# A change to a kernel

A Trainium2 kernel in raw Bass. Each change is traced through the code before it is run; then its result is given, and at the end why.

## The inputs

The reference program's inputs, by name, type and shape:

~~~text
L0_attn_x: float32 [16, 512, 256]
L0_attn_Wq: float32 [512, 256]
L0_attn_Wkv_down: float32 [64, 256]
L0_attn_Wk_up: float32 [512, 64]
L0_attn_Wv_up: float32 [512, 64]
L0_attn_Wo: float32 [256, 512]
L0_ffn_w_gate: float32 [704, 256]
L0_ffn_w_up: float32 [704, 256]
L0_ffn_w_down: float32 [256, 704]
~~~

## The kernel

This version passes the check below. Parts that the changes do not touch are left out, as marked.

~~~python
from contextlib import ExitStack
import concourse.bass as bass
from concourse import mybir
ALU = mybir.AluOpType
ACT = mybir.ActivationFunctionType
AX = mybir.AxisListType
F32 = mybir.dt.float32
F32R = mybir.dt.float32r
U32 = mybir.dt.uint32
P = 128
BLOCK = 16
EXPONENT = 0x7F800000
MAGIC = 1.5 * 2.0 ** 22
# ... lines 14 to 20 stand in the diff
    def plus(self, d):
        return At(self.c + d, self.k, self.i)
    def over(self, n):
        return At(self.c // n, self.k // n, self.i)
    def times(self, n, d=0):
        return At(self.c * n + d, self.k * n, self.i)
    def value(self):
        return self.c if self.i is None else self.i * self.k + self.c
    def n(self, per=1, add=0):
        return self.times(per, add).value()
    def any(self, per=1, add=0):
        return self.i is not None or self.c * per + add > 0
    def within(self, n):
        return self.i is not None or 0 <= self.c < n
def transformer_layer(nc, x, Wq, Wkv_down, Wk_up, Wv_up, Wo, w_gate, w_up, w_down, out):
    B, T, D = x.shape
    R = Wkv_down.shape[0]
    HD = Wq.shape[0]
    DH = 64
    H = HD // DH
    I = w_gate.shape[0]
    PAIRS = H // 2
    CH = T // P
    KD = D // P
    HALF = I // 2
    IB = [(a, min(P, HALF - a)) for a in range(0, HALF, P)]
    NB = len(IB)
    SLOTS = B * H
    assert R == DH == 64 and H == 2 * CH and T == 512 and KD == 2 and HALF % BLOCK == 0 and NB == 3
    assert B % 2 == 0 and B >= 6
    with ExitStack() as ctx:
        def sb(name, shape, dt=F32):
            return ctx.enter_context(nc.sbuf_tensor(name, shape, dt))
        def sem(name):
            return ctx.enter_context(nc.semaphore(name))
        x_in = sb("x_in", [P, 2, CH, D])
        acc = sb("acc", [P, 2, CH, D])
        xn = sb("xn", [P, 2, D])
        xq = sb("xq", [P, 2, D])
        xt_hi = sb("xt_hi", [P, 2, 2 * KD, T], F32R)
        xt_lo = sb("xt_lo", [P, 2, 2 * KD, T], F32R)
# ... lines 62 to 68 stand in the diff
        raw = sb("raw", [P, 2, T])
        inv_b = sb("inv_b", [R, 2, T])
        on = sb("on", [P, T])
        on_hi = sb("on_hi", [P, PAIRS, T], F32R)
        on_lo = sb("on_lo", [P, PAIRS, T], F32R)
        hid = sb("hid", [P, 2, HALF])
# ... lines 75 to 86 stand in the diff
        wd_lo = sb("wd_lo", [P, 2, NB, D], F32R)
        wqk_hi = sb("wqk_hi", [P, KD, H * R], F32R)
        wqk_lo = sb("wqk_lo", [P, KD, H * R], F32R)
        wov_hi = sb("wov_hi", [P, PAIRS, D], F32R)
        wov_lo = sb("wov_lo", [P, PAIRS, D], F32R)
# ... lines 92 to 98 left out
        stats = sb("stats", [P, 2, 6])
        mean_var = sb("mean_var", [P, 2, 2])
        rstd = sb("rstd", [P, 2, 2])
        minus_half = sb("minus_half", [P, 1])
# ... lines 103 to 105 left out
        NR = -(-I // P)
        gate_w = pflat[:, 0:NR * D].rearrange("p (n d) -> p n d", d=D)
# ... lines 108 to 113 left out
        up_w = aflat[:, 0:NR * D].rearrange("p (n d) -> p n d", d=D)
# ... lines 115 to 123 left out
        m0, m1, m2 = psum("m0"), psum("m1"), psum("m2")
        x_loaded = [[sem(f"x_loaded{b}{c}") for c in range(CH)] for b in range(2)]
        w_loaded = sem("w_loaded")
        f_loaded = sem("f_loaded")
# ... lines 128 to 138 stand in the diff
        xt_psum = sem("xt_psum")
        xt_hi_done = sem("xt_hi_done")
        xt_lo_done = sem("xt_lo_done")
        lat_psum = sem("lat_psum")
        lat_hi_done = sem("lat_hi_done")
        lat_lo_done = sem("lat_lo_done")
# ... lines 145 to 148 left out
        q_hi_done = sem("q_hi_done")
        q_lo_done = sem("q_lo_done")
# ... lines 151 to 163 left out
        on_done = sem("on_done")
        on_hi_done = sem("on_hi_done")
        on_lo_done = sem("on_lo_done")
        gate_psum = sem("gate_psum")
        up_psum = sem("up_psum")
# ... lines 169 to 175 stand in the diff
        down_psum = sem("down_psum")
        down_taken = sem("down_taken")
        wov_psum = sem("wov_psum")
        out_done = sem("out_done")
        out_stored = [[sem(f"out_stored{b}{j}") for j in range(2)] for b in range(2)]
        def next_chunk(t):
            s = t.over(H)
            n = s.plus(1).times(CH, t.c % H)
            return n if t.c % H < CH and n.within(B * CH) else None
        def norm_chunk(t):
            return next_chunk(t.plus(1))
        def q_pair(t):
            m = t.plus(3).over(2)
            return m if t.c % 2 and m.within(B * PAIRS) else None
        def lat_seq(t):
            s = t.over(H).plus(1)
            return s if t.c % H == 4 and s.within(B) else None
# ... lines 193 to 195 left out
        def wov_half(t):
            s = t.over(H).plus(-1)
            m = s.times(2, t.c % H - 3)
            return m if t.c % H in (3, 4) and m.within(B * 2) else None
# ... lines 200 to 203 left out
        LEAD = [At(c) for c in range(-H - 1, 0)]
        TAIL = [At(SLOTS + c) for c in range(5)]
        def lead_slots(slot):
            for t in LEAD:
                slot(t)
# ... lines 209 to 218 left out
        def early_jobs():
            yield ("lat", None, P, KD * P, wl_hi[:, :, :].rearrange("p k c -> p (k c)"),
                   wl_lo[:, :, :].rearrange("p k c -> p (k c)"), 1.0)
            for k in range(KD):
                yield ("qk", k, P, H * R, wqk_hi[:, k, :], wqk_lo[:, k, :], DH ** -0.5)
            for m in range(0, PAIRS, 2):
                yield ("wo_t", m, P, 2 * D, wo_t[:, m:m + 2, :].rearrange("p a d -> p (a d)"), None, 1.0)
            for m in range(0, PAIRS, 2):
# ... lines 227 to 245 stand in the diff
        for n in range(KD):
            WQUANT += [(down_w[:, n, j * HALF:(j + 1) * HALF], P, HALF) for j in range(2)]
        block = ctx.enter_context(nc.Block())
# ... lines 249 to 254 stand in the diff
            for c in range(CH):
                load_x(At(0), c)
            full = (I // P) * P
            sp.dma_start(wq_w, Wq.rearrange("(n p) d -> p n d", p=P)).then_inc(w_loaded, 16)
# ... lines 259 to 262 left out
            for u in range(2):
                for dst, src in ((wk_bd, Wk_up), (wv_bd, Wv_up)):
                    sp.dma_start(dst[u * DH:(u + 1) * DH, :, u * R:(u + 1) * R],
                                 src.rearrange("(n u p) r -> u p n r", u=2, p=DH)[u]).then_inc(w_loaded, 16)
            for dst, src in ((gate_w, w_gate), (up_w, w_up)):
# ... lines 268 to 274 stand in the diff
                    sp.wait_ge(neg_done, u.n(1, 1))
                    sp.dma_start(q_lo[R:R + 1, u.c % H, :].bitcast(F32), neg_max[:, u.c % 2, :].bitcast(F32)).then_inc(neg_placed[u.c % 2], 16)
                u = t.plus(-3)
                if u.within(SLOTS):
                    sp.wait_ge(inv_stored, u.n(16, 16))
                    sp.dma_start(inv_b[:, u.c % 2, :], inv_rows[u.c % 2:u.c % 2 + 1, :].broadcast_to([R, T])).then_inc(inv_spread, 16)
                u = t.plus(-2)
                if u.within(SLOTS):
                    sp.wait_ge(raw_done, u.n(1, 1))
                    sp.dma_start(den[:, u.c % 2, :], raw[R:R + 1, u.c % 2, :]).then_inc(den_moved, 16)
                    sp.wait_ge(inv_done, u.n(1, 1))
                    sp.dma_start(inv_rows[u.c % 2].rearrange("(p j) -> p j", p=32), inv_den[:, u.c % 2, :]).then_inc(inv_stored, 16)
                m = wov_half(t)
                if m is not None:
                    s, j = m.over(2), m.c % 2
                    if t.i is None:
# ... lines 291 to 299 stand in the diff
                for j in range(2):
                    sp.wait_ge(out_stored[b][j], 16 * B // 2)
        @block.gpsimd
        def _(pool):
            pool.memset(pflat[:, NR * D + KD * I:NR * D + KD * I + 2 * PAIRS * P], 0.0).then_inc(zeroed, 1)
            pool.memset(ident[:, :], 0.0).then_inc(const_ready, 1)
            pool.memset(minus_half[:, :], -0.5).then_inc(const_ready, 1)
# ... lines 307 to 313 stand in the diff
                    pool.wait_ge(inv_spread, u.n(16, 16))
                    if m.any():
# ... lines 316 to 333 stand in the diff
        def _(act):
            def jobs(numbers):
                for n in numbers:
                    _, _, rows, cols, hi, _, factor = JOBS[n]
                    act.wait_ge(w_psum, n + 1)
                    act.activation(hi, WBANKS[n % 4][0:rows, 0:cols], ACT.Copy, scale=factor).then_inc(w_hi_done, 1)
            def slot(t):
                def exp(kc):
                    if t.within(SLOTS):
                        act.wait_ge(st_psum, t.n(CH, kc + 1))
                        if t.any(CH, kc + 1 - 2 * CH):
                            act.wait_ge(pv_done, t.n(CH, kc + 1 - 2 * CH))
# ... lines 346 to 362 stand in the diff
                    act.activation(lat[:, s.c % 2, :], m1[:, :], ACT.Copy).then_inc(lat_hi_done, 1)
                    act.activation(lat1[0:R, s.c % 2, :], m1[0:R, :], ACT.Copy).then_inc(lat_hi_done, 1)
                m = q_pair(t)
                if m is not None:
                    act.wait_ge(q_psum, m.n(1, 1))
                    if m.any(2 * CH, 2 * CH - CH * H):
                        act.wait_ge(st_psum, m.n(2 * CH, 2 * CH - CH * H))
                    for u in range(2):
# ... lines 371 to 376 stand in the diff
                    act.wait_ge(xt_psum, n.n(1, 1))
                    act.activation(xt_hi[:, b, :, c * P:(c + 1) * P], m2[:, :].rearrange("p (k q) -> p k q", k=2 * KD),
                                   ACT.Copy).then_inc(xt_hi_done, 1)
                s = ltok_seq(t)
# ... lines 381 to 393 left out
                    act.activation(on_hi[:, m.c % PAIRS, :], on[:, :], ACT.Copy).then_inc(on_hi_done, 1)
                u = t.plus(-1)
                if u.within(SLOTS):
                    act.wait_ge(pv_done, u.n(CH, CH))
# ... lines 398 to 436 stand in the diff
                    if lo is not None:
                        dve.wait_ge(w_hi_done, n + 1)
                        dve.scalar_tensor_tensor(lo, WBANKS[n % 4][0:rows, 0:cols], factor, hi.bitcast(F32),
                                                 ALU.mult, ALU.subtract).then_inc(w_lo_done, 1)
            def max_rows(t, qc):
                u = t.plus(2)
                if u.within(SLOTS):
# ... lines 444 to 449 stand in the diff
                    if u.over(2).any(16):
                        dve.wait_ge(neg_placed[u.c % 2], u.over(2).n(16))
                    dve.tensor_scalar(neg_max[:, u.c % 2, :], m2[0:CH, 0:P], -1.0, None, ALU.mult).then_inc(neg_done, 1)
                if t.within(SLOTS):
                    h = hid[:, t.c % 2, :]
                    dve.wait_ge(tanh_done, t.n(1, 1))
                    dve.scalar_tensor_tensor(h, h, 1.0, m0[:, 0:HALF], ALU.add, ALU.mult).then_inc(silu_done, 1)
# ... lines 457 to 469 stand in the diff
                    s, c, j = u.over(H), u.c % H // 2, u.c % 2
# ... lines 471 to 478 stand in the diff
                            dve.wait_ge(out_stored[s.c % 2][c // 2], s.over(2).n(16))
# ... lines 480 to 490 stand in the diff
                    a = acc[:, s.c % 2, 2 * j:2 * j + 2, :].rearrange("p c d -> p (c d)")
# ... lines 492 to 515 stand in the diff
                    dve.tensor_tensor(lat_tok[:, s.c % 2, :, 0:R], m2[:, :].rearrange("p (c r) -> p c r", c=CH)[:, :, 0:R],
                                      lat_part[:, :, :], ALU.add).then_inc(ltok_done, 1)
                u = t.plus(-2)
                if u.within(SLOTS):
                    dve.wait_ge(den_moved, u.n(16, 16))
# ... lines 521 to 556 stand in the diff
            def limbs(dst, terms):
                ms = [m for lh, ll, rh, rl in terms for m in ((lh, rh), (lh, rl), (ll, rh))]
# ... lines 559 to 568 stand in the diff
                    if kind == "gu":
                        w, k, a, rows = index
                        for r in range(0, rows, P):
                            m = min(P, rows - r)
                            last = pe.transpose(bank[:, r:r + m], w[0:m, a + r // P, k * P:(k + 1) * P], ident[0:m, 0:m])
                    elif kind == "down":
                        a, w = index
                        for k in range(KD):
                            last = pe.transpose(bank[0:w, k * P:(k + 1) * P], down_w[:, k, a:a + w], ident[:, :])
                    elif kind == "lat":
                        for k in range(KD):
                            last = pe.transpose(bank[:, k * P:(k + 1) * P], latw[:, k * P:(k + 1) * P], ident[:, :])
# ... lines 581 to 604 left out
            def m2_free(t):
                if next_chunk(t) is not None:
                    pe.wait_ge(xt_hi_done, next_chunk(t).n(1, 1))
                    pe.wait_ge(xt_lo_done, next_chunk(t).n(1, 1))
# ... lines 609 to 619 stand in the diff
                u = t.plus(2)
                if u.within(SLOTS):
                    s, m = u.over(H), u.over(2)
# ... lines 623 to 630 left out
            def attend(t, kc):
                if t.within(SLOTS):
                    s, h = t.over(H), t.c % H
                    if kc == 0:
                        pe.wait_ge(q_lo_done, t.n(1, 1))
                        pe.wait_ge(neg_placed[t.c % 2], t.over(2).n(16, 16))
                    if t.any(CH, kc - 1):
                        pe.wait_ge(exp_done, t.n(CH, kc - 1))
                    keys = slice(kc * P, (kc + 1) * P)
                    pe.matmul(st[kc % 2][:, :], lat[:, s.c % 2, keys], q_hi[:, h, :], start=True, stop=False)
                    pe.matmul(st[kc % 2][:, :], lat1[:, s.c % 2, keys], q_lo[:, h, :], start=False, stop=True).then_inc(st_psum, 1)
                u = t.plus(-1)
                if u.within(SLOTS):
                    s = u.over(H)
                    if kc == 0:
                        if u.any():
                            pe.wait_ge(raw_done, u.n())
                        pe.wait_ge(ltok_done, s.n(1, 1))
                    pe.wait_ge(exp_done, u.n(CH, kc + 1))
                    pe.matmul(po[:, :], lat_tok[:, s.c % 2, kc, :], probs[:, u.c % 2, kc, :],
                              start=(kc == 0), stop=(kc == CH - 1)).then_inc(pv_done, 1)
            def slot(t):
                if t.within(SLOTS):
                    s, c, j = t.over(H), t.c % H // 2, t.c % 2
# ... lines 655 to 662 stand in the diff
                        cols = slice(off + j * HALF, off + (j + 1) * HALF)
                        limbs(dst[:, 0:HALF], [(xt_hi[:, b, KD + k, tok], xt_lo[:, b, KD + k, tok], wgu_hi[:, k, cols],
                                                wgu_lo[:, k, cols]) for k in range(KD)]).then_inc(done, 1)
                u = t.plus(1)
                if u.within(SLOTS):
                    m2_free(t.plus(-1))
                    pe.wait_ge(mx_taken, u.n(CH, CH))
                    pe.transpose(m2[0:CH, 0:P], row_max[:, u.c % 2, :], ident[:, :]).then_inc(mt_psum, 1)
# ... lines 671 to 683 stand in the diff
                attend(t, 1)
                query_scores(t, 2)
                query_scores(t, 3)
                if u.within(SLOTS):
                    if t.within(SLOTS):
                        pe.wait_ge(silu_done, t.n(1, 1))
                    else:
                        if u.any():
                            pe.wait_ge(down_taken, u.n())
                    pe.wait_ge(ht_lo_done, u.n(1, 1))
# ... lines 694 to 714 stand in the diff
                        pe.wait_ge(hid_done, t.n(1, 1))
                    else:
                        m1_free(t.plus(-1))
                        m1_free(t.plus(-2))
                if s is not None:
                    b = s.c % 2
                    pe.wait_ge(xt_lo_done, s.n(CH, CH))
                    limbs(m1[:, :], [(wl_hi[:, k, :], wl_lo[:, k, :], xt_hi[:, b, k, :], xt_lo[:, b, k, :])
                                     for k in range(KD)]).then_inc(lat_psum, 1)
                m = q_pair(t)
                if m is not None:
# ... lines 726 to 746 stand in the diff
                                                src[:, n.c % 2, k * P:(k + 1) * P], ident[:, :])
                    last.then_inc(xt_psum, 1)
                if s is not None:
                    pe.wait_ge(lat_lo_done, s.n(1, 1))
                    for c in range(CH):
                        last = pe.transpose(m2[:, c * P:(c + 1) * P], lat[:, s.c % 2, c * P:(c + 1) * P].bitcast(F32), ident[:, :])
# ... lines 753 to 764 stand in the diff
_INS = ['L0_attn_x', 'L0_attn_Wq', 'L0_attn_Wkv_down', 'L0_attn_Wk_up', 'L0_attn_Wv_up', 'L0_attn_Wo',
        'L0_ffn_w_gate', 'L0_ffn_w_up', 'L0_ffn_w_down']
def kernel(**inputs):
# ... lines 768 to 777 left out
    shape = inputs['L0_attn_x'].shape
# ... lines 779 to 781 left out
~~~

## The check

Each version is built for the chip and then run in the instruction-level simulator with its race detector on. The run must end, and the outputs must be finite and agree with the reference within bounds. A version can fail by a data race, a semaphore race, a deadlock, NaN or inf, wrong values, a read of memory that it has not written, or a refusal by the build. The simulator fills memory that was never written with NaN and refuses most reads of bytes that still belong to an earlier tile.

## Change 1, to the kernel above

~~~diff
--- before.py
+++ after.py
@@ -14,7 +14,8 @@
 LEAST_SCALE = 1e-12
 SHRINK = 1.0 + 2.0 ** -22
 LN_EPS = 1e-5
-QUANT_STEPS = 10
+SCALE_STEPS = 4
+ROUND_STEPS = 4
 class At:
     def __init__(self, c, k=0, i=None):
         self.c, self.k, self.i = c, k, i
@@ -62,7 +63,6 @@
         lat = sb("lat", [P, 2, T], F32R)
         lat1 = sb("lat1", [R + 1, 2, T], F32R)
         lat_tok = sb("lat_tok", [P, 2, CH, P])
-        lat_part = sb("lat_part", [P, CH, R])
         q_hi = sb("q_hi", [P, H, T], F32R)
         q_lo = sb("q_lo", [R + 1, H, T], F32R)
         probs = sb("probs", [P, 2, CH, T])
@@ -75,12 +75,12 @@
         hq = sb("hq", [P, 2, NB * P])
         ht_hi = sb("ht_hi", [P, 2, NB, P], F32R)
         ht_lo = sb("ht_lo", [P, 2, NB, P], F32R)
-        qa = sb("qa", [P, HALF])
-        qe = sb("qe", [P, HALF])
-        amax = sb("amax", [P, HALF // BLOCK])
-        scale = sb("scale", [P, HALF // BLOCK])
-        scale_up = sb("scale_up", [P, HALF // BLOCK])
-        inv_scale = sb("inv_scale", [P, HALF // BLOCK])
+        h_norm = sb("h_norm", [P, HALF])
+        x_norm = sb("x_norm", [P, D])
+        lat_part = x_norm[:, :].rearrange("p (c r) -> p c r", c=CH)
+        NBH, NBX = HALF // BLOCK, D // BLOCK
+        h_small = sb("h_small", [P, 2, 4, NBH])
+        x_small = sb("x_small", [P, 2, 4, NBX])
         wgu_hi = sb("wgu_hi", [P, KD, 2 * I], F32R)
         wgu_lo = sb("wgu_lo", [P, KD, 2 * I], F32R)
         wd_hi = sb("wd_hi", [P, 2, NB, D], F32R)
@@ -128,11 +128,17 @@
         ones_ready = sem("ones_ready")
         const_ready = sem("const_ready")
         zeroed = sem("zeroed")
-        w_step = sem("w_step")
+        w_scales = sem("w_scales")
+        w_norm_done = sem("w_norm_done")
+        w_round = sem("w_round")
+        wq_done = sem("wq_done")
         w_psum = sem("w_psum")
         w_hi_done = sem("w_hi_done")
         w_lo_done = sem("w_lo_done")
-        x_step = sem("x_step")
+        x_scales = sem("x_scales")
+        x_norm_done = sem("x_norm_done")
+        x_round = sem("x_round")
+        xq_done = sem("xq_done")
         stats_step = sem("stats_step")
         rstd_step = sem("rstd_step")
         xn_done = sem("xn_done")
@@ -169,7 +175,10 @@
         tanh_done = sem("tanh_done")
         silu_done = sem("silu_done")
         hid_done = sem("hid_done")
-        h_step = sem("h_step")
+        h_scales = sem("h_scales")
+        h_norm_done = sem("h_norm_done")
+        h_round = sem("h_round")
+        hq_done = sem("hq_done")
         ht_psum = sem("ht_psum")
         ht_hi_done = sem("ht_hi_done")
         ht_lo_done = sem("ht_lo_done")
@@ -227,19 +236,28 @@
                 yield ("ov", m, P, 2 * D, wov_hi[:, m:m + 2, :].rearrange("p a d -> p (a d)"),
                        wov_lo[:, m:m + 2, :].rearrange("p a d -> p (a d)"), 1.0)
         def late_jobs():
-            for k in range(KD):
-                for w, off in ((gate_w, 0), (up_w, I)):
-                    for n in range(0, NR, 4):
+            for w, off in ((gate_w, 0), (up_w, I)):
+                for n in range(0, NR, 4):
+                    for k in range(KD):
                         rows = min(4 * P, I - n * P)
                         a = off + n * P
                         yield ("gu", (w, k, n, rows), P, rows, wgu_hi[:, k, a:a + rows], wgu_lo[:, k, a:a + rows], 1.0)
             for j in range(2):
                 for n, (a, w) in enumerate(IB):
                     yield ("down", (j * HALF + a, w), w, D, wd_hi[0:w, j, n, :], wd_lo[0:w, j, n, :], 0.5)
+        def w_set(n):
+            return h_norm if n % 2 == 0 else on
         EARLY = list(early_jobs())
         JOBS = EARLY + list(late_jobs())
         WBANKS = [st[0], st[1], po, m0]
         LOWS = [sum(job[5] is not None for job in JOBS[:n]) for n in range(len(JOBS) + 1)]
+        def lead_work(t):
+            i = t.c + H + 1
+            quants = (min(2 * i, len(WQUANT)), min(2 * i + 2, len(WQUANT)))
+            ends = [0, 0, 0, 0, 1, 1, 1, 1, 1]
+            late = [0, 0, 0, 0, 4, 6, 8, 8, len(JOBS) - len(EARLY)]
+            last = [ends[n] * len(EARLY) + late[n] * ends[n] for n in range(H + 1)]
+            return range(*quants), range(last[i - 1] if i else 0, last[i])
         WQUANT = []
         for w in (gate_w, up_w):
             WQUANT += [(w[:, n, :], min(P, I - n * P), D) for n in range(NR)]
@@ -249,6 +267,8 @@
         @block.sync
         def _(sp):
             def load_x(s, c):
+                if s.i is None and s.c == 1 and c == 0:
+                    sp.wait_ge(w_psum, len(EARLY))
                 if s.i is None and s.c >= 2:
                     sp.wait_ge(down_taken, s.plus(-2).n(H, 2 * c + 1))
                 sp.dma_start(x_in[:, s.c % 2, c, :], x[s.value(), c * P:(c + 1) * P, :]).then_inc(x_loaded[s.c % 2][c], 16)
@@ -268,7 +288,6 @@
                 sp.dma_start(dst[:, 0:I // P, :], src[0:full, :].rearrange("(n p) d -> p n d", p=P)).then_inc(f_loaded, 16)
                 sp.dma_start(dst[0:I - full, I // P, :], src[full:I, :]).then_inc(f_loaded, 16)
             sp.dma_start(down_w, w_down.rearrange("(n p) i -> p n i", p=P)).then_inc(f_loaded, 16)
-            sp.wait_ge(w_psum, len(EARLY))
             def slot(t):
                 u = t.plus(1)
                 if u.within(SLOTS):
@@ -291,9 +310,9 @@
                         sp.wait_ge(out_done, m.n(1, 1))
                     sp.dma_start(out[s.value(), j * 2 * P:(j + 1) * 2 * P, :].rearrange("(c p) d -> p c d", p=P),
                                  acc[:, s.c % 2, 2 * j:2 * j + 2, :]).then_inc(out_stored[s.c % 2][j], 16)
-                s = t.over(H).plus(2)
-                if t.c % 2 and s.plus(-1).within(B - 1):
-                    load_x(s, t.c % H // 2)
+                s = t.plus(-2).over(H).plus(2)
+                if t.c % 2 == 0 and s.plus(-1).within(B - 1):
+                    load_x(s, (t.c - 2) % H // 2)
             lead_slots(slot)
             all_slots(sp, slot)
             for b in range(2):
@@ -307,7 +326,23 @@
             pool.wait_ge(const_ready, 2)
             pool.affine_select(out=ident[:, :], in_=ident[:, :], compare_op=ALU.not_equal, fill=1.0,
                                base=0, pattern=[[-1, P]], channel_multiplier=1).then_inc(const_ready, 1)
+            def blocks(ap):
+                return ap.rearrange("p (b e) -> p b e", e=BLOCK)
+            def times_blocks(dst, src, per_block):
+                rows, cols = src.shape
+                return pool.tensor_tensor(blocks(dst), blocks(src),
+                                          per_block.unsqueeze(2).broadcast_to([rows, cols // BLOCK, BLOCK]), ALU.mult)
             def slot(t):
+                if t.within(SLOTS):
+                    if t.any():
+                        pool.wait_ge(hq_done, t.n())
+                    pool.wait_ge(h_scales, t.n(SCALE_STEPS, SCALE_STEPS))
+                    times_blocks(h_norm[:, :], hid[:, t.c % 2, :], h_small[:, t.c % 2, 3, :]).then_inc(h_norm_done, 1)
+                n = norm_chunk(t)
+                if n is not None:
+                    pool.wait_ge(stats_step, n.n(4, 4))
+                    pool.tensor_tensor(rstd[:, n.c % 2, 1:2], rstd[:, n.c % 2, 0:1], minus_half[:, :],
+                                       ALU.pow).then_inc(rstd_step, 1)
                 u = t.plus(-3)
                 if u.within(SLOTS):
                     v, m = u.c % 2, u.over(2)
@@ -316,18 +351,47 @@
                         pool.wait_ge(on_hi_done, m.n())
                     if m.any():
                         pool.wait_ge(on_lo_done, m.n())
+                    if v and t.within(SLOTS):
+                        pool.wait_ge(h_norm_done, t.n(1, 1))
+                    elif v:
+                        pool.wait_ge(hq_done, SLOTS)
+                    if v and n is not None:
+                        pool.wait_ge(rstd_step, n.n(1, 1))
                     pool.tensor_tensor(on[v * R:(v + 1) * R, :], raw[0:R, v, :], inv_b[:, v, :], ALU.mult).then_inc(on_done, 1)
                     if v:
-                        pool.wait_ge(on_hi_done, m.n(1, 1))
-                        if m.over(PAIRS).any(2):
-                            pool.wait_ge(wov_psum, m.over(PAIRS).n(2))
-                        pool.tensor_tensor(on_lo[:, m.c % PAIRS, :], on[:, :], on_hi[:, m.c % PAIRS, :].bitcast(F32),
-                                           ALU.subtract).then_inc(on_lo_done, 1)
-                n = norm_chunk(t)
+                        pool.wait_ge(on_done, u.n(1, 1))
                 if n is not None:
-                    pool.wait_ge(stats_step, n.n(4, 4))
-                    pool.tensor_tensor(rstd[:, n.c % 2, 1:2], rstd[:, n.c % 2, 0:1], minus_half[:, :],
-                                       ALU.pow).then_inc(rstd_step, 1)
+                    if n.any():
+                        pool.wait_ge(xq_done, n.n())
+                    pool.wait_ge(x_scales, n.n(SCALE_STEPS, SCALE_STEPS))
+                    times_blocks(x_norm[:, :], xn[:, n.c % 2, :], x_small[:, n.c % 2, 3, :]).then_inc(x_norm_done, 1)
+                if t.within(SLOTS):
+                    pool.wait_ge(h_round, t.n(ROUND_STEPS, ROUND_STEPS))
+                    if t.any(1, -1):
+                        pool.wait_ge(ht_psum, t.n(1, -1))
+                    times_blocks(hq[:, t.c % 2, 0:HALF], h_norm[:, :], h_small[:, t.c % 2, 1, :]).then_inc(hq_done, 1)
+                if u.within(SLOTS) and u.c % 2:
+                    m = u.over(2)
+                    pool.wait_ge(on_hi_done, m.n(1, 1))
+                    if m.over(PAIRS).any(2):
+                        pool.wait_ge(wov_psum, m.over(PAIRS).n(2))
+                    pool.tensor_tensor(on_lo[:, m.c % PAIRS, :], on[:, :], on_hi[:, m.c % PAIRS, :].bitcast(F32),
+                                       ALU.subtract).then_inc(on_lo_done, 1)
+                if n is not None:
+                    pool.wait_ge(x_round, n.n(ROUND_STEPS, ROUND_STEPS))
+                    if n.any(1, -1):
+                        pool.wait_ge(xt_psum, n.n(1, -1))
+                    times_blocks(xq[:, n.c % 2, :], x_norm[:, :], x_small[:, n.c % 2, 1, :]).then_inc(xq_done, 1)
+                if t.i is None and t.c < 0:
+                    for q in lead_work(t)[0]:
+                        w, rows, cols = WQUANT[q]
+                        small = h_small[0:rows, q % 2, :, 0:cols // BLOCK]
+                        if q >= 2:
+                            pool.wait_ge(wq_done, q - 1)
+                        pool.wait_ge(w_scales, SCALE_STEPS * (q + 1))
+                        times_blocks(w_set(q)[0:rows, 0:cols], w[0:rows, :], small[:, 3, :]).then_inc(w_norm_done, 1)
+                        pool.wait_ge(w_round, ROUND_STEPS * (q + 1))
+                        times_blocks(w[0:rows, :], w_set(q)[0:rows, 0:cols], small[:, 1, :]).then_inc(wq_done, 1)
             lead_slots(slot)
             all_slots(pool, slot)
         @block.scalar
@@ -346,17 +410,16 @@
                         act.activation(probs[:, t.c % 2, kc, :], st[kc % 2][:, :], ACT.Exp).then_inc(exp_done, 1)
                 if t.within(SLOTS):
                     act.wait_ge(gate_psum, t.n(1, 1))
-                    if t.any(QUANT_STEPS, -QUANT_STEPS):
-                        act.wait_ge(h_step, t.n(QUANT_STEPS, -QUANT_STEPS))
+                    if t.any(1, -1):
+                        act.wait_ge(h_round, t.n(ROUND_STEPS, -ROUND_STEPS))
                     act.activation(hid[:, t.c % 2, :], m0[:, 0:HALF], ACT.Tanh, scale=0.5).then_inc(tanh_done, 1)
                 exp(0)
-                u = t.plus(-1)
+                u = t.plus(-2)
                 if u.within(SLOTS):
                     act.wait_ge(ht_psum, u.n(1, 1))
                     act.activation(ht_hi[:, u.c % 2, :, :], m2[:, 0:NB * P].rearrange("p (k q) -> p k q", k=NB),
                                    ACT.Copy).then_inc(ht_hi_done, 1)
                 exp(1)
-                exp(2)
                 s = lat_seq(t)
                 if s is not None:
                     act.wait_ge(lat_psum, s.n(1, 1))
@@ -371,6 +434,7 @@
                         for v in range(2):
                             act.activation(q_hi[v * R:(v + 1) * R, 2 * (m.c % PAIRS) + u, :], m1[u * R:(u + 1) * R, :],
                                            ACT.Copy).then_inc(q_hi_done, 1)
+                exp(2)
                 n = next_chunk(t)
                 if n is not None:
                     c, b = n.c % CH, n.over(CH).c % 2
@@ -398,39 +462,30 @@
                     if u.any(1, -1):
                         act.wait_ge(on_done, u.n(1, -1))
                     act.activation(raw[:, u.c % 2, :], po[:, :], ACT.Copy).then_inc(raw_done, 1)
-            jobs(range(len(EARLY)))
-            lead_slots(slot)
-            jobs(range(len(EARLY), len(JOBS)))
+            for t in LEAD:
+                jobs(lead_work(t)[1])
+                slot(t)
             all_slots(act, slot)
         @block.vector
         def _(dve):
-            def quantise(src, dst, rows, cols, step, done, least):
-                nb = cols // BLOCK
-                def blocks(ap):
-                    return ap.rearrange("p (b e) -> p b e", e=BLOCK)
-                def wide(ap):
-                    return ap.unsqueeze(2).broadcast_to([rows, nb, BLOCK])
-                a, e = qa[0:rows, 0:cols], qe[0:rows, 0:cols]
-                am, sc, su, inv = (v[0:rows, 0:nb] for v in (amax, scale, scale_up, inv_scale))
-                dve.tensor_reduce(am, blocks(src), AX.X, ALU.max, apply_absolute_value=True).then_inc(step, 1)
-                dve.wait_ge(step, done.n(1, 1))
-                dve.tensor_scalar(su, am, SHRINK / 6.0, SHRINK * least, ALU.mult, ALU.max).then_inc(step, 1)
-                dve.tensor_scalar(sc, am, 1.0 / 6.0, least, ALU.mult, ALU.max).then_inc(step, 1)
-                dve.wait_ge(step, done.n(1, 2))
-                dve.reciprocal(inv, su).then_inc(step, 1)
-                dve.wait_ge(step, done.n(1, 4))
-                dve.tensor_tensor(blocks(a), blocks(src), wide(inv), ALU.mult).then_inc(step, 1)
-                dve.wait_ge(step, done.n(1, 5))
+            def scales(src, small, step, done):
+                rows, cols = src.shape
+                b = src.rearrange("p (b e) -> p b e", e=BLOCK)
+                least = 2 * LEAST_SCALE if step is h_scales else LEAST_SCALE
+                dve.tensor_reduce(small[:, 0, :], b, AX.X, ALU.max, apply_absolute_value=True).then_inc(step, 1)
+                dve.wait_ge(step, done.n(SCALE_STEPS, 1))
+                dve.tensor_scalar(small[:, 2, :], small[:, 0, :], SHRINK / 6.0, SHRINK * least, ALU.mult, ALU.max).then_inc(step, 1)
+                dve.tensor_scalar(small[:, 1, :], small[:, 0, :], 1.0 / 6.0, least, ALU.mult, ALU.max).then_inc(step, 1)
+                dve.wait_ge(step, done.n(SCALE_STEPS, 2))
+                dve.reciprocal(small[:, 3, :], small[:, 2, :]).then_inc(step, 1)
+            def to_grid(a, e, step, done):
                 dve.tensor_scalar(e.bitcast(U32), a.bitcast(U32), EXPONENT, None, ALU.bitwise_and).then_inc(step, 1)
-                dve.wait_ge(step, done.n(1, 6))
+                dve.wait_ge(step, done.n(ROUND_STEPS, 1))
                 dve.tensor_scalar(e, e, 1.0, MAGIC, ALU.max, ALU.mult).then_inc(step, 1)
-                dve.wait_ge(step, done.n(1, 7))
+                dve.wait_ge(step, done.n(ROUND_STEPS, 2))
                 dve.tensor_tensor(a, a, e, ALU.add).then_inc(step, 1)
-                dve.wait_ge(step, done.n(1, 8))
+                dve.wait_ge(step, done.n(ROUND_STEPS, 3))
                 dve.tensor_tensor(a, a, e, ALU.subtract).then_inc(step, 1)
-                dve.wait_ge(step, done.n(1, 9))
-                dve.tensor_tensor(blocks(dst), blocks(a), wide(sc), ALU.mult).then_inc(step, 1)
-                dve.wait_ge(step, done.n(1, QUANT_STEPS))
             def jobs(numbers):
                 for n in numbers:
                     _, _, rows, cols, hi, lo, factor = JOBS[n]
@@ -444,6 +499,17 @@
                     dve.wait_ge(mx_psum, u.n(CH, qc + 1))
                     dve.tensor_reduce(row_max[:, u.c % 2, qc:qc + 1], mx[qc % 2][:, :], AX.X, ALU.max).then_inc(mx_taken, 1)
             def slot(t):
+                n = norm_chunk(t)
+                if n is not None:
+                    s, c, b = n.over(CH), n.c % CH, n.c % 2
+                    chunk = x_in[:, s.c % 2, c, :]
+                    dve.wait_ge(x_loaded[s.c % 2][c], s.over(2).n(16, 16))
+                    dve.bn_stats(stats[:, b, :], chunk).then_inc(stats_step, 1)
+                    dve.wait_ge(stats_step, n.n(4, 1))
+                    dve.memset(rstd[:, b, 0:1], LN_EPS).then_inc(stats_step, 1)
+                    dve.bn_aggr(mean_var[:, b, :], stats[:, b, :]).then_inc(stats_step, 1)
+                    dve.wait_ge(stats_step, n.n(4, 3))
+                    dve.tensor_tensor(rstd[:, b, 0:1], mean_var[:, b, 1:2], rstd[:, b, 0:1], ALU.add).then_inc(stats_step, 1)
                 u = t.plus(1)
                 if u.within(SLOTS):
                     dve.wait_ge(mt_psum, u.n(1, 1))
@@ -457,13 +523,27 @@
                     dve.wait_ge(up_psum, t.n(1, 1))
                     dve.wait_ge(silu_done, t.n(1, 1))
                     dve.tensor_tensor(h, h, m1[:, 0:HALF], ALU.mult).then_inc(hid_done, 1)
+                    dve.wait_ge(hid_done, t.n(1, 1))
+                    if t.any(1, -1):
+                        dve.wait_ge(hq_done, t.n(1, -1))
+                    scales(h, h_small[:, t.c % 2, :, :], h_scales, t)
                 max_rows(t, 0)
                 max_rows(t, 1)
-                u = t.plus(-1)
+                u = t.plus(-2)
                 if u.within(SLOTS):
                     dve.wait_ge(ht_hi_done, u.n(1, 1))
                     dve.tensor_tensor(ht_lo[:, u.c % 2, :, :], m2[:, 0:NB * P].rearrange("p (k q) -> p k q", k=NB),
                                       ht_hi[:, u.c % 2, :, :].bitcast(F32), ALU.subtract).then_inc(ht_lo_done, 1)
+                if n is not None:
+                    dve.wait_ge(rstd_step, n.n(1, 1))
+                    if n.any(1, -1):
+                        dve.wait_ge(xt_psum, n.n(1, -1))
+                    dve.tensor_scalar(xn[:, b, :], chunk, mean_var[:, b, 0:1], rstd[:, b, 1:2],
+                                      ALU.subtract, ALU.mult).then_inc(xn_done, 1)
+                    dve.wait_ge(xn_done, n.n(1, 1))
+                    if n.any(1, -1):
+                        dve.wait_ge(xq_done, n.n(1, -1))
+                    scales(xn[:, b, :], x_small[:, b, :, :], x_scales, n)
                 max_rows(t, 2)
                 max_rows(t, 3)
                 if u.within(SLOTS):
@@ -471,8 +551,7 @@
                     a = acc[:, s.c % 2, c, :]
                     dve.wait_ge(down_psum, u.n(1, 1))
                     if j:
-                        if u.any():
-                            dve.wait_ge(down_taken, u.n())
+                        dve.wait_ge(down_taken, u.n())
                         before = a
                     else:
                         if s.over(2).any(16):
@@ -480,11 +559,20 @@
                         before = x_in[:, s.c % 2, c, :]
                     dve.tensor_tensor(a, m0[:, 0:D], before, ALU.add).then_inc(down_taken, 1)
                 if t.within(SLOTS):
-                    dve.wait_ge(hid_done, t.n(1, 1))
-                    if t.any(1, -1):
-                        dve.wait_ge(ht_psum, t.n(1, -1))
-                    quantise(hid[:, t.c % 2, :], hq[:, t.c % 2, 0:HALF], P, HALF, h_step, t.times(QUANT_STEPS),
-                             2 * LEAST_SCALE)
+                    dve.wait_ge(h_norm_done, t.n(1, 1))
+                    to_grid(h_norm[:, :], hid[:, t.c % 2, :], h_round, t)
+                s = lat_seq(t)
+                if s is not None:
+                    dve.wait_ge(lat_hi_done, s.n(2, 1))
+                    low = lat[R:P, s.c % 2, :]
+                    dve.tensor_tensor(low, m1[R:P, :], low.bitcast(F32), ALU.subtract).then_inc(lat_lo_done, 1)
+                m = q_pair(t)
+                if m is not None:
+                    for v in range(2):
+                        h = 2 * (m.c % PAIRS) + v
+                        dve.wait_ge(q_hi_done, m.n(4, 2 * v + 2))
+                        dve.tensor_tensor(q_lo[0:R, h, :], m1[v * R:(v + 1) * R, :], q_hi[v * R:(v + 1) * R, h, :].bitcast(F32),
+                                          ALU.subtract).then_inc(q_lo_done, 1)
                 m = wov_half(t)
                 if m is not None:
                     s, j = m.over(2), m.c % 2
@@ -492,24 +580,12 @@
                     dve.wait_ge(wov_psum, m.n(1, 1))
                     dve.wait_ge(down_taken, s.n(H, H))
                     dve.tensor_tensor(a, m0[:, :], a, ALU.add).then_inc(out_done, 1)
-                s = lat_seq(t)
-                if s is not None:
-                    dve.wait_ge(lat_hi_done, s.n(2, 1))
-                    low = lat[R:P, s.c % 2, :]
-                    dve.tensor_tensor(low, m1[R:P, :], low.bitcast(F32), ALU.subtract).then_inc(lat_lo_done, 1)
-                m = q_pair(t)
+                m = next_chunk(t)
                 if m is not None:
-                    for u in range(2):
-                        h = 2 * (m.c % PAIRS) + u
-                        dve.wait_ge(q_hi_done, m.n(4, 2 * u + 2))
-                        dve.tensor_tensor(q_lo[0:R, h, :], m1[u * R:(u + 1) * R, :], q_hi[u * R:(u + 1) * R, h, :].bitcast(F32),
-                                          ALU.subtract).then_inc(q_lo_done, 1)
-                n = next_chunk(t)
-                if n is not None:
-                    c, b = n.c % CH, n.over(CH).c % 2
-                    dve.wait_ge(xt_hi_done, n.n(1, 1))
-                    dve.tensor_tensor(xt_lo[:, b, :, c * P:(c + 1) * P], m2[:, :].rearrange("p (k q) -> p k q", k=2 * KD),
-                                      xt_hi[:, b, :, c * P:(c + 1) * P].bitcast(F32), ALU.subtract).then_inc(xt_lo_done, 1)
+                    c, v = m.c % CH, m.over(CH).c % 2
+                    dve.wait_ge(xt_hi_done, m.n(1, 1))
+                    dve.tensor_tensor(xt_lo[:, v, :, c * P:(c + 1) * P], m2[:, :].rearrange("p (k q) -> p k q", k=2 * KD),
+                                      xt_hi[:, v, :, c * P:(c + 1) * P].bitcast(F32), ALU.subtract).then_inc(xt_lo_done, 1)
                 s = ltok_seq(t)
                 if s is not None:
                     dve.wait_ge(ltok_part, s.n(1, 1))
@@ -521,36 +597,34 @@
                     if u.any(16, -16):
                         dve.wait_ge(inv_stored, u.n(16, -16))
                     dve.reciprocal(inv_den[:, u.c % 2, :], den[:, u.c % 2, :]).then_inc(inv_done, 1)
-                n = norm_chunk(t)
                 if n is not None:
-                    s, c, b = n.over(CH), n.c % CH, n.c % 2
-                    chunk = x_in[:, s.c % 2, c, :]
-                    dve.wait_ge(x_loaded[s.c % 2][c], s.over(2).n(16, 16))
-                    if n.any(1, -1):
-                        dve.wait_ge(xt_psum, n.n(1, -1))
-                    dve.bn_stats(stats[:, b, :], chunk).then_inc(stats_step, 1)
-                    dve.wait_ge(stats_step, n.n(4, 1))
-                    dve.memset(rstd[:, b, 0:1], LN_EPS).then_inc(stats_step, 1)
-                    dve.bn_aggr(mean_var[:, b, :], stats[:, b, :]).then_inc(stats_step, 1)
-                    dve.wait_ge(stats_step, n.n(4, 3))
-                    dve.tensor_tensor(rstd[:, b, 0:1], mean_var[:, b, 1:2], rstd[:, b, 0:1], ALU.add).then_inc(stats_step, 1)
-                    dve.wait_ge(rstd_step, n.n(1, 1))
-                    dve.tensor_scalar(xn[:, b, :], chunk, mean_var[:, b, 0:1], rstd[:, b, 1:2],
-                                      ALU.subtract, ALU.mult).then_inc(xn_done, 1)
-                    dve.wait_ge(xn_done, n.n(1, 1))
-                    quantise(xn[:, b, :], xq[:, b, :], P, D, x_step, n.times(QUANT_STEPS), LEAST_SCALE)
+                    dve.wait_ge(x_norm_done, n.n(1, 1))
+                    to_grid(x_norm[:, :], xq[:, n.c % 2, :], x_round, n)
+            def weight_scales(q):
+                w, rows, cols = WQUANT[q]
+                if q >= 2:
+                    dve.wait_ge(wq_done, q - 1)
+                scales(w[0:rows, :], h_small[0:rows, q % 2, :, 0:cols // BLOCK], w_scales, At(q))
             dve.memset(lat1[R:R + 1, :, :].bitcast(F32), 1.0).then_inc(ones_ready, 1)
             dve.memset(hq[:, :, HALF:NB * P], 0.0).then_inc(ones_ready, 1)
             dve.memset(wd_hi[:, :, NB - 1, :].bitcast(F32), 0.0).then_inc(ones_ready, 1)
             dve.memset(wd_lo[:, :, NB - 1, :].bitcast(F32), 0.0).then_inc(ones_ready, 1)
-            jobs(range(len(EARLY)))
-            dve.wait_ge(w_psum, len(EARLY))
-            dve.memset(lat_tok[:, :, :, R:P], 1.0).then_inc(ones_ready, 1)
-            lead_slots(slot)
-            dve.wait_ge(f_loaded, 16 * 5)
-            for n, (w, rows, cols) in enumerate(WQUANT):
-                quantise(w[0:rows, :], w[0:rows, :], rows, cols, w_step, At(n * QUANT_STEPS), LEAST_SCALE)
-            jobs(range(len(EARLY), len(JOBS)))
+            for t in LEAD:
+                quants, js = lead_work(t)
+                jobs(js)
+                if 0 in js:
+                    dve.wait_ge(w_psum, len(EARLY))
+                    dve.memset(lat_tok[:, :, :, R:P], 1.0).then_inc(ones_ready, 1)
+                slot(t)
+                for q in quants:
+                    if q == 0:
+                        dve.wait_ge(f_loaded, 16 * 5)
+                        weight_scales(0)
+                    if q + 1 < len(WQUANT):
+                        weight_scales(q + 1)
+                    w, rows, cols = WQUANT[q]
+                    dve.wait_ge(w_norm_done, q + 1)
+                    to_grid(w_set(q)[0:rows, 0:cols], hid[0:rows, q % 2, 0:cols], w_round, At(q))
             all_slots(dve, slot)
         @block.tensor
         def _(pe):
@@ -559,10 +633,22 @@
                 for n, (a, b) in enumerate(ms):
                     last = pe.matmul(dst, a, b, start=(n == 0), stop=(n == len(ms) - 1))
                 return last
+            QUANTS = {}
+            for n, job in enumerate(JOBS):
+                if job[0] == "gu":
+                    w, _, a, rows = job[1]
+                    QUANTS[n] = (NR if w is up_w else 0) + a + -(-rows // P)
+                elif job[0] == "down":
+                    QUANTS[n] = len(WQUANT)
             def jobs(numbers):
                 for n in numbers:
                     kind, index = JOBS[n][:2]
                     bank = WBANKS[n % 4]
+                    if n == 0:
+                        pe.wait_ge(const_ready, 3)
+                        pe.wait_ge(w_loaded, 16 * 8)
+                    if n in QUANTS:
+                        pe.wait_ge(wq_done, QUANTS[n])
                     if n >= 4:
                         pe.wait_ge(w_hi_done, n - 3)
                         pe.wait_ge(w_lo_done, LOWS[n - 3])
@@ -609,11 +695,9 @@
                 elif ltok_seq(t) is not None:
                     pe.wait_ge(ltok_part, ltok_seq(t).n(1, 1))
                     pe.wait_ge(ltok_done, ltok_seq(t).n(1, 1))
-                elif t.plus(-1).within(SLOTS):
-                    if t.any():
-                        pe.wait_ge(ht_hi_done, t.n())
-                    if t.any():
-                        pe.wait_ge(ht_lo_done, t.n())
+                elif t.plus(-2).within(SLOTS):
+                    pe.wait_ge(ht_hi_done, t.n(1, -1))
+                    pe.wait_ge(ht_lo_done, t.n(1, -1))
                 elif t.plus(1).within(SLOTS):
                     pe.wait_ge(neg_done, t.n(1, 2))
             def query_scores(t, qc):
@@ -655,8 +739,8 @@
                     b, tok = s.c % 2, slice(c * P, (c + 1) * P)
                     if wov_half(t.plus(-1)) is not None:
                         pe.wait_ge(out_done, wov_half(t.plus(-1)).n(1, 1))
-                    if t.any(1, -1):
-                        pe.wait_ge(down_taken, t.n(1, -1))
+                    if t.any(1, -2):
+                        pe.wait_ge(down_taken, t.n(1, -2))
                     for dst, off, done in ((m0, 0, gate_psum), (m1, I, up_psum)):
                         if off:
                             m1_free(t.plus(-1))
@@ -671,13 +755,13 @@
                 query_scores(t, 0)
                 query_scores(t, 1)
                 attend(t, 0)
-                u = t.plus(-1)
+                u = t.plus(-2)
                 if u.within(SLOTS):
                     if t.plus(1).within(SLOTS):
                         pe.wait_ge(neg_done, t.n(1, 2))
                     else:
                         m2_free(t.plus(-1))
-                    pe.wait_ge(h_step, u.n(QUANT_STEPS, QUANT_STEPS))
+                    pe.wait_ge(hq_done, u.n(1, 1))
                     for k in range(NB):
                         last = pe.transpose(m2[:, k * P:(k + 1) * P], hq[:, u.c % 2, k * P:(k + 1) * P], ident[:, :])
                     last.then_inc(ht_psum, 1)
@@ -694,21 +778,6 @@
                     b, j = u.c % 2, u.c % 2
                     limbs(m0[:, 0:D], [(ht_hi[:, b, k, :], ht_lo[:, b, k, :], wd_hi[:, j, k, :], wd_lo[:, j, k, :])
                                        for k in range(NB)]).then_inc(down_psum, 1)
-                attend(t, 2)
-                m = wov_half(t)
-                if m is not None:
-                    if (At(SLOTS) if t.c >= SLOTS and t.i is None else t).any():
-                        pe.wait_ge(down_taken, (At(SLOTS) if t.c >= SLOTS and t.i is None else t).n())
-                    if m.any():
-                        pe.wait_ge(out_done, m.n())
-                    s = m.over(2)
-                    pe.wait_ge(on_hi_done, s.n(PAIRS, PAIRS))
-                    pe.wait_ge(on_lo_done, s.n(PAIRS, PAIRS))
-                    for c in range(2):
-                        tok = slice((2 * (m.c % 2) + c) * P, (2 * (m.c % 2) + c + 1) * P)
-                        last = limbs(m0[:, c * D:(c + 1) * D], [(on_hi[:, p, tok], on_lo[:, p, tok], wov_hi[:, p, :], wov_lo[:, p, :])
-                                                                for p in range(PAIRS)])
-                    last.then_inc(wov_psum, 1)
                 s = lat_seq(t)
                 if s is not None or q_pair(t) is not None:
                     if t.within(SLOTS):
@@ -726,21 +795,37 @@
                     b, cols = m.over(PAIRS).c % 2, slice(m.c % PAIRS * P, (m.c % PAIRS + 1) * P)
                     limbs(m1[:, :], [(wqk_hi[:, k, cols], wqk_lo[:, k, cols], xt_hi[:, b, k, :], xt_lo[:, b, k, :])
                                      for k in range(KD)]).then_inc(q_psum, 1)
+                attend(t, 2)
+                m = wov_half(t)
+                if m is not None:
+                    if t.within(SLOTS):
+                        pe.wait_ge(down_taken, t.n(1, -1))
+                    else:
+                        pe.wait_ge(down_taken, SLOTS)
+                    if m.any():
+                        pe.wait_ge(out_done, m.n())
+                    s = m.over(2)
+                    pe.wait_ge(on_hi_done, s.n(PAIRS, PAIRS))
+                    pe.wait_ge(on_lo_done, s.n(PAIRS, PAIRS))
+                    for c in range(2):
+                        tok = slice((2 * (m.c % 2) + c) * P, (2 * (m.c % 2) + c + 1) * P)
+                        last = limbs(m0[:, c * D:(c + 1) * D], [(on_hi[:, p, tok], on_lo[:, p, tok], wov_hi[:, p, :], wov_lo[:, p, :])
+                                                                for p in range(PAIRS)])
+                    last.then_inc(wov_psum, 1)
                 n = next_chunk(t)
                 s = ltok_seq(t)
                 if n is not None or s is not None:
-                    if t.plus(-1).within(SLOTS):
-                        if t.any():
-                            pe.wait_ge(ht_hi_done, t.n())
-                        if t.any():
-                            pe.wait_ge(ht_lo_done, t.n())
+                    if t.plus(-2).within(SLOTS):
+                        pe.wait_ge(ht_hi_done, t.n(1, -1))
+                        pe.wait_ge(ht_lo_done, t.n(1, -1))
                     elif t.plus(1).within(SLOTS):
                         pe.wait_ge(neg_done, t.n(1, 2))
                     else:
                         m2_free(t.plus(-1))
                         m2_free(t.plus(-2))
                 if n is not None:
-                    pe.wait_ge(x_step, n.n(QUANT_STEPS, QUANT_STEPS))
+                    pe.wait_ge(xn_done, n.n(1, 1))
+                    pe.wait_ge(xq_done, n.n(1, 1))
                     for v, src in enumerate((xn, xq)):
                         for k in range(KD):
                             last = pe.transpose(m2[:, (v * KD + k) * P:(v * KD + k + 1) * P],
@@ -753,12 +838,11 @@
                     last.then_inc(ltok_psum, 1)
                 attend(t, 3)
             pe.wait_ge(const_ready, 3)
-            pe.wait_ge(w_loaded, 16 * 8)
-            jobs(range(len(EARLY)))
-            pe.wait_ge(ones_ready, 5)
-            lead_slots(slot)
-            pe.wait_ge(w_step, QUANT_STEPS * len(WQUANT))
-            jobs(range(len(EARLY), len(JOBS)))
+            for t in LEAD:
+                jobs(lead_work(t)[1])
+                if t.c == -4:
+                    pe.wait_ge(ones_ready, 5)
+                slot(t)
             pe.wait_ge(w_hi_done, len(JOBS))
             pe.wait_ge(w_lo_done, LOWS[-1])
             all_slots(pe, slot)
~~~

### Trace

1. Hunks in order.
- Constants: `QUANT_STEPS` becomes `SCALE_STEPS = 4`, `ROUND_STEPS = 4`.
- Buffers: `qa`, `qe` and the scale tiles go; `h_norm`, `x_norm`, `h_small`, `x_small` come; `lat_part` becomes a view of `x_norm`.
- Semaphores: `w_step`, `x_step`, `h_step` each split into scales, norm_done, round and q_done.
- `late_jobs` reordered; `w_set` alternates `h_norm` and `on`; `lead_work` spreads quants and jobs over `LEAD`.
- SP: the `w_psum` wait moves into `load_x`; loads move to even slots.
- Pool: takes the block multiplies; `pow` first, `on_lo` later; weight quants.
- ACT: `hid` guard is `h_round`; `ht_hi` lags two slots; `exp(2)` moves.
- DVE: `scales`, `to_grid` (scratch in `hid`, `xq`), blocks reordered.
- PE: `QUANTS` waits, lag two for `ht`, `wov` moved, `ones_ready` at `t.c == -4`.

2. Sizes: T=512, CH=4, H=8, R=64, D=256, `LEAD` is t=-9..-1. `x_norm` has 256 columns, equal to `lat_part`'s 4×64. HALF lies in 272..384. With NR=6, `WQUANT` has 16 entries (14 with NR=5). `lead_work` gives q=2i,2i+1 at i=t+9, so i=0..7 cover all 16. `last` = 0,0,0,0,E+4,E+6,E+8,E+8,all: early jobs and four gate jobs at t=-5, up jobs at -4 and -3, down jobs at -1.

3. Is there a cycle in the lead? Gate jobs at i=4 wait `wq_done` ≥ 4 and NR; DVE finished q=0..7 in i=0..3. Up jobs at i=5 need NR+4=10; q=8,9 run at the end of i=4. Up jobs at i=6 need 2·NR=12; q=10,11 end i=5. Down jobs need all, done by i=7. `f_loaded` is issued by SP ahead of every slot wait. SP: t=-6 gives s=At(1), c=0, waiting `w_psum` ≥ E, met at PE's t=-5; x[1] is first read at t=-1. No cycle.

4. Chunk schedule. `next_chunk(t)`: n=(t//8+1)·4+t%8 for t%8<4, so t=-8..-5 gives n=0..3 and t=0..3 gives n=4..7. `norm_chunk` runs one slot earlier: t=-9..-6, then t=-1..2. `ltok_seq` is left out; since its transposes follow `lat_lo_done` (t%8=4) and `m2_free` treats it apart from `next_chunk`, it falls at t%8 between 4 and 7.

5. The alias: does anything order `lat_part` against `x_norm`? Three accesses matter.
- (a) The write of `lat_part`, counted by `ltok_part`, sits in ACT lines 381–393, left out. It was unchanged, so it cannot name `x_round` or `xq_done`.
- Earlier `x_norm` users for sequence 0: DVE `to_grid` for n=3 at t=-6, Pool's `xq` multiply reading `x_norm` for n=3, incrementing `xq_done` to 4. PE waits `xq_done` n.n(1,1)=4 at t=-5 before the transposes, and ACT waits `xt_psum` 4 at t=-5. ACT's later write of `lat_part` is therefore ordered after them. Closed.
- (b) DVE reads `lat_part` with `.then_inc(ltok_done, 1)`. The next writer is Pool's `times_blocks(x_norm...)` for n=4 at t=-1, after `xq_done` ≥ 4 and `x_scales` ≥ 20. No `ltok_done` wait stands in Pool.
- `x_scales` comes from DVE `scales` in slot -1. If `ltok_seq` falls at t%8≤6, the `lat_part` read is an earlier DVE instruction, and later DVE instructions with self-waits separate it from `scales`; Pool waits on a later increment from the same in-order queue. If it fell at t%8=7, the read would come after `scales` in the same slot, unordered against Pool. PE's `lat` transposes use `s = ltok_seq(t)` with `lat_lo_done` s.n(1,1); 4, 5 or 6 all leave it ordered. The deciding definition is not printed.

6. `hid` as scratch. `to_grid(h_norm, hid[t%2])` writes `hid` after `h_norm_done` t+1, so Pool's read of `hid` is complete. ACT's tanh at t waits `h_round` ≥ 4(t−1), the full round of slot t−2, same parity. Closed. For t=0,1 the scratch was last used by weight rounds: down jobs wait `wq_done` all, which follows `w_round`; PE's `gate_psum` at t=0 comes after those jobs. Ordered through PE.

7. `h_norm` and `h_small`. Pool's write at t waits `hq_done` ≥ t, its own read at t−1, which followed `h_round` 4t. `h_small[t%2]` rewrite waits `hq_done` ≥ t−1. At t=0, `h_scales` follows `gate_psum`, hence all `wq_done`. Weights: `weight_scales(q)` waits `wq_done` q−1 (q−2 done); Pool does likewise before `w_set(q)`. DVE scratch `hid[q%2]` reuse follows `w_norm_done` q+1, after `wq_done` q−1. `weight_scales(q+1)` before `to_grid(q)` needs only q−1 done. No cycle. Row 1 `small[:,1]` is incremented third and completes before the fourth on the FIFO queue; Pool waits 4.

8. `xq` as scratch. `to_grid(x_norm, xq[n%2])` writes `xq`, last read by PE transposes of n−2. DVE waited `xt_psum` n−1 earlier in the slot before writing `xn`. Closed. `xn[b]` was also read by Pool for n−2: Pool's `x_norm_done` precedes `xq_done` n−1, which PE awaited before `xt_psum` n−1. Closed. `rstd[b,0]` memset against Pool's `pow` of n−2: DVE waited `rstd_step` n−1 two slots ago. `rstd[b,1]` written by Pool after `stats_step`, which follows the `xn` write of n−2 and its `xn_done` self-wait.

9. `m0` in a slot: gate, silu read, down (waits `silu_done`), `wov` (waits `down_taken` t−1, the count after u=t−2). Gate at t waits `down_taken` t−2, the down of slot t−1 (u=t−3). Matches. Tail: t=SLOTS gives u=S−2, t=S+1 gives u=S−1, waiting `down_taken` u.n(); `wov` at S+3 waits SLOTS.

10. `out_done` needs `down_taken` s.n(H,H): last u=8s+7 runs at t=8s+9, before `wov` at 8s+11. `load_x` for s≥2 waits `down_taken` 8(s−2)+2c+1, from u=8(s−2)+2c at t=u+2; SP issues at that same t (t=2: s=2,c=0, count 1). Inside the dynamic loop (`s.i` not None) this wait is skipped, so order must come from SP's other waits. In slot t SP waits `neg_done` t+2, `raw_done` and `inv_done` for u=t−2. DVE's `inv_done` reciprocal at slot t stands after the `down_taken` add of slot t. The read of `x_in` is thus earlier on DVE. `bn_stats` and `xn` reads were a sequence earlier. Closed by `inv_done`.

11. Cycle check in a steady slot. DVE `to_grid(h)` needs Pool's first op only. Pool: `pow` needs DVE's opening stats; `on` needs `inv_spread` from SP slot t, behind `neg_done`, early on DVE; `x_norm` needs `x_scales`, behind `rstd_step` and `xt_psum` n−1 (older slot); `hq` needs `h_round` and `ht_psum` t−1, which PE gives in slot t after `hq_done` t−1. `on_lo` needs ACT's `on_hi` copy late in slot t; PE's `wov` at t=8s+11 needs pair 4s+3, u=8s+7, slot 8s+10. Final DVE `to_grid(x)` needs `x_norm_done`. No loop.

12. `m2` and `m1`. `ht` transposes wait `neg_done` t+2; `xt` transposes wait `ht_*_done` t−1. `m2_free(-1)`: `ltok_seq` or `neg_done` 1. At t=-4 PE waits `ones_ready` 5, given by DVE at t=-5. `on` as `w_set`: first attention write at t=3, after all weights; 512 columns suffice. Pool operands are all SBUF; `hq` padding stays zeroed. SBUF change is small: two HALF tiles and `lat_part` out, `h_norm`, `x_norm` in.

13. Weighing. No printed line gives a certain fault. The riskiest new access is Pool's write of `x_norm` over `lat_part`, closed only indirectly by `pool.wait_ge(x_scales, ...)` and dependent on the unprinted `ltok_seq`; next is the loop's `load_x`, closed by `inv_done`. A race at the alias remains possible; the forecast is a pass.

Verdict before the run: it passes the check (chance of passing: 57 in 100).

### Result

The version passed the check.

## Why change 1 passed

A near version failed with a data race:

~~~text
RaceCondition: Single-core race (core 0)
WRITE(h_norm) without proper synchronization with prior op READ(h_norm) which is Pool instruction #60, but this WRITE is only synchronized with Pool instructions through #59.
Prior Instruction I-757 :  PL TensorTensor wait:S[h_round]>=4 out=[dt.float32@hq_set:[[768, 128], [1, 352]]] in=[dt.float32@h_norm_set:[[352, 128], [1, 352]], dt.float32@h_small_set+22:[[176, 128], [1, 22], [0, 16]]] op=AluOpType.mult  update:S[hq_done]++1
[cut]
~~~

From that version to this one:

~~~diff
--- before.py
+++ after.py
@@ -335,4 +335,6 @@
             def slot(t):
                 if t.within(SLOTS):
+                    if t.any():
+                        pool.wait_ge(hq_done, t.n())
                     pool.wait_ge(h_scales, t.n(SCALE_STEPS, SCALE_STEPS))
                     times_blocks(h_norm[:, :], hid[:, t.c % 2, :], h_small[:, t.c % 2, 3, :]).then_inc(h_norm_done, 1)
@@ -350,6 +352,16 @@
                     if m.any():
                         pool.wait_ge(on_lo_done, m.n())
+                    if v and t.within(SLOTS):
+                        pool.wait_ge(h_norm_done, t.n(1, 1))
+                    elif v:
+                        pool.wait_ge(hq_done, SLOTS)
+                    if v and n is not None:
+                        pool.wait_ge(rstd_step, n.n(1, 1))
                     pool.tensor_tensor(on[v * R:(v + 1) * R, :], raw[0:R, v, :], inv_b[:, v, :], ALU.mult).then_inc(on_done, 1)
+                    if v:
+                        pool.wait_ge(on_done, u.n(1, 1))
                 if n is not None:
+                    if n.any():
+                        pool.wait_ge(xq_done, n.n())
                     pool.wait_ge(x_scales, n.n(SCALE_STEPS, SCALE_STEPS))
                     times_blocks(x_norm[:, :], xn[:, n.c % 2, :], x_small[:, n.c % 2, 3, :]).then_inc(x_norm_done, 1)
@@ -375,4 +387,6 @@
                         w, rows, cols = WQUANT[q]
                         small = h_small[0:rows, q % 2, :, 0:cols // BLOCK]
+                        if q >= 2:
+                            pool.wait_ge(wq_done, q - 1)
                         pool.wait_ge(w_scales, SCALE_STEPS * (q + 1))
                         times_blocks(w_set(q)[0:rows, 0:cols], w[0:rows, :], small[:, 3, :]).then_inc(w_norm_done, 1)
~~~

The tightest place is `h_norm`, a single buffer that Pool writes and reads in every slot. The write `times_blocks(h_norm[:, :], hid...)` of slot t must follow the read `times_blocks(hq..., h_norm[:, :], h_small[:, t.c % 2, 1, :])` of slot t−1. `pool.wait_ge(hq_done, t.n())` orders them: that read raises `hq_done` to t.

The near version lacks this wait. Its prior instruction, I-757, has `h_round>=4`, `h_small_set+22` (row 1, with 352/16 = 22) and `hq_done++1`: the read of slot 0. The writer is cut from the message and is likely the `h_norm` write of slot 1. That write is left with `h_scales` ≥ 8 only. DVE's guard before `scales`, `hq_done` at `t.n(1, -1)`, reaches back to slot t−2 and asks nothing at t=1.

The deciding rule is read from the message together with that writer, whose engine the cut message does not print: in the race detector a Pool write counts as ordered after an earlier Pool read only through synchronisation, not through queue order. The Trainium skill, "GPSIMD Engine Reference", is narrower. It warns of one core reading partitions that another core wrote, while here each core handles the same 16 partitions in both instructions. It does not say whether this pair harms a chip; not run.

The trace in hindsight. The forecast was right. Step 7 decided it: "Pool's write at t waits `hq_done` ≥ t, its own read at t−1". Step 13 ranked the `lat_part` alias as riskiest instead, and left that wait unnamed.

Step 8 is false in "two slots ago": the wait lies two chunks back, which for n=4 (t=-1) is n=2 at t=-7, six slots earlier. The order still holds.

Steps 4 and 5 rested on the left-out `ltok_seq` and the unseen write of `lat_part`; step 10 on the left-out `all_slots`; step 11 on the unseen slot of the `on_hi` copy. The pass shows no simulator race at the alias or at `load_x`. The message fixes HALF=352, so NR=6 and `WQUANT` has 16 entries.

To carry over. When work moves onto Pool and a single scratch buffer is both written and read there in every loop trip, check that synchronisation, not queue order, puts the write of trip t after Pool's own read in trip t−1, as the wait on that read's semaphore does here. A guard on another engine that reaches back two trips, as for a double-buffered tile, does not cover it.
